# A change to a kernel

A Trainium2 kernel in Tile for eight cores. Each change is traced through the code before it is run; then its result is given, and at the end why.

## The inputs

From the reference program:

~~~python
kernel_name = 'mk_flamingo_gated_d1_seqx_r4_00dab9'
~~~

The reference program's inputs, by name, type and shape, before any split over the cores:

~~~text
x: bfloat16 [4, 512, 512]
ctx_512: bfloat16 [4, 512, 128]
g_xattn: bfloat16 [1]
g_ffn: bfloat16 [1]
L0_xattn_Wq: bfloat16 [512, 512]
L0_xattn_Wkv_expand: bfloat16 [1024, 128]
L0_xattn_Wout: bfloat16 [512, 512]
L0_ffn_w_gating: bfloat16 [2, 512, 2048]
L0_ffn_w_linear: bfloat16 [2048, 512]
~~~

## The kernel

This version passes the check below.

~~~python
import numpy as np
import ml_dtypes
import concourse.tile as tile
import concourse.bass as bass
from concourse import mybir
from concourse.masks import make_identity
from concourse.libnrt import ArmIdentity
from concourse.kernels.custom_comms.operand import get_peer_info
ALL = ("core_a", "core_b", "hbm")
BF = mybir.dt.bfloat16
F32 = mybir.dt.float32
U16 = mybir.dt.uint16
I32 = mybir.dt.int32
ALU = mybir.AluOpType
ACT = mybir.ActivationFunctionType
POOL = mybir.EngineType.Pool
SCALE = float(1.0 / np.sqrt(np.float32(32.0)))
EPS = 1e-5
MIN16 = 1.5 * 2.0 ** -6
def input_shard_spec():
    return {
        "x": (("core_a", "core_b"), None, None),
        "ctx_512": (("core_a", "core_b"), None, None),
        "L0_ffn_w_gating": (None, None, ALL),
        "L0_ffn_w_linear": (ALL, None),
    }
def quant_bf16(nc, tmp, out, in_, shape, tag):
    t = tmp.tile([128] + shape, U16, name="qt" + tag)
    m = tmp.tile([128] + shape, BF, name="qm" + tag)
    r = tmp.tile([128] + shape, BF, name="qr" + tag)
    nc.vector.tensor_scalar(out=t[:], in0=in_.bitcast(U16), scalar1=0x7F80, scalar2=0x40,
                            op0=ALU.bitwise_and, op1=ALU.bitwise_or)
    nc.vector.tensor_scalar(out=m[:], in0=t[:].bitcast(BF), scalar1=MIN16, scalar2=16.0,
                            op0=ALU.max, op1=ALU.mult)
    nc.vector.tensor_tensor(out=r[:], in0=in_, in1=m[:], op=ALU.add)
    nc.vector.tensor_tensor(out=out, in0=r[:], in1=m[:], op=ALU.subtract)
def kernel(tc, ins, outs):
    nc = tc.nc
    x, ctx = ins["x"], ins["ctx_512"]
    wq, wkv, wout = ins["L0_xattn_Wq"], ins["L0_xattn_Wkv_expand"], ins["L0_xattn_Wout"]
    wg, wl = ins["L0_ffn_w_gating"], ins["L0_ffn_w_linear"]
    gx, gf = ins["g_xattn"], ins["g_ffn"]
    out = outs[0]
    groups = [list(range(8))]
    pid = nc.sync.partition_id()
    par = nc.sync.snap(pid % 2)
    tri = (np.arange(128)[:, None] <= (2 * np.arange(64)[None, :] + np.arange(2)[:, None, None]))
    mask_d = nc.inline_tensor(np.concatenate([tri, tri], axis=2).astype(ml_dtypes.bfloat16), name="mask_tri")
    with (
        tc.sbuf_pool(name="const", bufs=1) as const,
        tc.sbuf_pool(name="work", bufs=2) as work,
        tc.sbuf_pool(name="qtmp", bufs=2) as qtmp,
        tc.sbuf_pool(name="ffn", bufs=3) as ffn,
        tc.psum_pool(name="ps_t", bufs=2) as ps_t,
        tc.psum_pool(name="ps_a", bufs=2) as ps_a,
        tc.psum_pool(name="ps_s", bufs=2) as ps_s,
        tc.manual_schedule(engines={mybir.EngineType.PE, mybir.EngineType.Activation, mybir.EngineType.DVE}),
    ):
        ctx_sb = const.tile([128, 4, 128], BF, name="ctx_sb")
        nc.scalar.dma_start(out=ctx_sb[:], in_=ctx[0].rearrange("(p k) f -> p k f", p=128))
        wkv_sb = const.tile([128, 8, 128], BF, name="wkv_sb")
        nc.scalar.dma_start(out=wkv_sb[:], in_=wkv.rearrange("(p k) f -> p k f", p=128))
        x_sb = const.tile([128, 2, 512], BF, name="x_sb")
        xv = x[0].rearrange("(b p two) d -> p b two d", p=128, two=2)
        nc.sync.dma_start(out=x_sb[:], in_=xv[:, :, bass.ds(par, 1), :].rearrange("p b o d -> p b (o d)"))
        wq_sb = const.tile([128, 4, 512], BF, name="wq_sb")
        nc.sync.dma_start(out=wq_sb[:], in_=wq.rearrange("(k p) f -> p k f", p=128))
        wg_sb = const.tile([128, 2, 4, 256], BF, name="wg_sb")
        for g in range(2):
            nc.sync.dma_start(out=wg_sb[:, g], in_=wg[g].rearrange("(k p) f -> p k f", p=128))
        mask = const.tile([128, 128], BF, name="mask")
        nc.sync.dma_start(out=mask[:], in_=mask_d[bass.ds(par, 1)].rearrange("o p c -> p (o c)"))
        wout_sb = const.tile([128, 4, 512], BF, name="wout_sb")
        nc.sync.dma_start(out=wout_sb[:], in_=wout.rearrange("(k p) f -> p k f", p=128))
        wl_sb = const.tile([128, 2, 512], BF, name="wl_sb")
        nc.sync.dma_start(out=wl_sb[:], in_=wl.rearrange("(k p) f -> p k f", p=128))
        g_sb = const.tile([128, 2], BF, name="g_sb")
        nc.sync.dma_start(out=g_sb[:, 0:1], in_=gx.rearrange("(o a) -> o a", o=1).to_broadcast((128, 1)))
        nc.sync.dma_start(out=g_sb[:, 1:2], in_=gf.rearrange("(o a) -> o a", o=1).to_broadcast((128, 1)))
        warm = const.tile([128, 512], BF, name="warm")
        nc.vector.memset(warm[:], 0.0)
        neghalf = const.tile([128, 1], F32, name="neghalf")
        nc.gpsimd.memset(neghalf[:], -0.5)
        ident = const.tile([128, 128], BF, name="ident")
        make_identity(nc, ident[:])
        qpad = const.tile([128, 4, 4, 256], BF, name="qpad")
        for g in range(4):
            nc.gpsimd.memset(qpad[:, g].bitcast(F32), 0.0)
        v1 = const.tile([128, 4, 16, 33], BF, name="v1")
        nc.gpsimd.memset(v1[:, :, :, 32:33], 1.0)
        P = [const.tile([128, 16, 256], BF, name="P0"), const.tile([128, 16, 512], BF, name="P1")]
        for b in range(2):
            nc.gpsimd.memset(P[b][:, :, 0:64].bitcast(F32), 0.0)
        warm_e = const.tile([128, 1], F32, name="warm_e")
        nc.scalar.activation(out=warm_e[:], in_=warm[:, 0:1], func=ACT.Exp)
        th = const.tile([128, 2], F32, name="th")
        pw = ps_a.tile([128, 512], F32, name="pa")
        for i in range(7):
            nc.tensor.matmul(pw[:], lhsT=warm[:, 0:128], rhs=warm[:], start=True, stop=True)
        def transposes(srcs):
            pt = ps_t.tile([128, 1024], BF, name="pt")
            for i, s in enumerate(srcs):
                nc.tensor.transpose(pt[:, i * 128:(i + 1) * 128], s, ident[:])
            return pt
        def layernorm_stats(src, name):
            st = work.tile([128, 6], F32, name=name + "st")
            mv = work.tile([128, 2], F32, name=name + "mv")
            rstd = work.tile([128, 1], F32, name=name + "rs")
            nc.vector.bn_stats(out=st[:], in_=src)
            nc.vector.bn_aggr(out=mv[:], in_=st[:])
            ve = work.tile([128, 1], F32, name=name + "ve")
            nc.vector.tensor_scalar(out=ve[:], in0=mv[:, 1:2], scalar1=EPS, scalar2=None, op0=ALU.add)
            nc.gpsimd.tensor_tensor(out=rstd[:], in0=ve[:], in1=neghalf[:], op=ALU.pow)
            return mv[:, 0:1], rstd[:]
        kT = const.tile([128, 4, 512], BF, name="kT")
        wqT = const.tile([128, 4, 512], BF, name="wqT")
        woutT = const.tile([128, 4, 512], BF, name="woutT")
        xnT = const.tile([128, 4, 256], BF, name="xnT")
        ctxT = const.tile([128, 512], BF, name="ctxT")
        wkvT = const.tile([128, 1024], BF, name="wkvT")
        def kproj(g):
            pk = ps_a.tile([128, 512], F32, name="pa")
            nc.tensor.matmul(pk[:], lhsT=wkvT[:, g * 128:(g + 1) * 128], rhs=ctxT[:], start=True, stop=True)
            nc.scalar.copy(out=kT[:, g, :], in_=pk[:])
        def vproj(k):
            pv = ps_a.tile([128, 512], F32, name="pa")
            nc.tensor.matmul(pv[:], lhsT=ctxT[:, k * 128:(k + 1) * 128], rhs=wkvT[:, 512:1024], start=True, stop=True)
            nc.scalar.copy(out=v1[:, k, :, 0:32], in_=pv[:].rearrange("p (h d) -> p h d", d=32))
        def wT(dst, src, i, copy):
            pt = transposes([src[:, o, (i + j) * 128:(i + j + 1) * 128] for j in range(2) for o in range(4)])
            copy(out=dst[:, i:i + 2, :].rearrange("p i o -> p (i o)"), in_=pt[:])
        def qproj(g):
            pq = ps_a.tile([128, 512], F32, name="pa")
            for i in range(4):
                nc.tensor.matmul(pq[:, :256], lhsT=wqT[:, i, g * 128:(g + 1) * 128], rhs=xnT[:, i, :],
                                 start=(i == 0), stop=(i == 3))
            qT = work.tile([128, 256], BF, name="qT")
            nc.scalar.copy(out=qT[:], in_=pq[:, :256])
            for h in range(4):
                rows = slice(32 * h, 32 * h + 32)
                nc.vector.tensor_copy(out=qpad[rows, g, h, :], in_=qT[rows, :])
        def mask_mul(dst, n):
            nc.vector.tensor_tensor(out=dst[:, :, 64:192], in0=dst[:, :, 64:192],
                                    in1=mask[:].unsqueeze(1).to_broadcast((128, n, 128)), op=ALU.mult)
        def scores0(g):
            s = ps_s.tile([128, 1024], F32, name="s")
            for h in range(4):
                o = (h // 2) * 512 + (h % 2) * 192
                nc.tensor.matmul(s[:, o:o + 64], lhsT=kT[:, g, 128:256], rhs=qpad[:, g, h, 64:128],
                                 start=True, stop=True)
                nc.tensor.matmul(s[:, o + 64:o + 192], lhsT=kT[:, g, 0:128], rhs=qpad[:, g, h, 0:128],
                                 start=True, stop=True)
            dst = P[0][:, 4 * g:4 * g + 4]
            nc.scalar.activation(
                out=dst[:, :, 64:256].rearrange("p (b h) c -> p b h c", b=2),
                in_=s[:].rearrange("p (b c) -> p b c", b=2)[:, :, :384].rearrange("p b (h c) -> p b h c", h=2),
                func=ACT.Exp, scale=SCALE)
        def mask0(g):
            mask_mul(P[0][:, 4 * g:4 * g + 4], 4)
        def scores1(i):
            g, hp = i // 2, i % 2
            s = ps_s.tile([128, 1024], F32, name="s")
            for j in range(2):
                h, o = 2 * hp + j, 512 * j
                for kb, c, q0, n in ((3, 0, 192, 64), (2, 64, 128, 128), (1, 192, 128, 128), (0, 320, 128, 128)):
                    nc.tensor.matmul(s[:, o + c:o + c + n], lhsT=kT[:, g, kb * 128:(kb + 1) * 128],
                                     rhs=qpad[:, g, h, q0:q0 + n], start=True, stop=True)
            nc.scalar.activation(out=P[1][:, 2 * i:2 * i + 2, 64:512],
                                 in_=s[:].rearrange("p (b c) -> p b c", b=2)[:, :, :448], func=ACT.Exp, scale=SCALE)
        def mask1(i):
            mask_mul(P[1][:, 2 * i:2 * i + 2], 2)
        at = [const.tile([128, 16, 32], BF, name=f"at{b}") for b in range(2)]
        rec = const.tile([128, 2, 16], F32, name="rec")
        def av(b, half):
            n = 2 * b + 2
            po = ps_a.tile([128, 512], F32, name="pa")
            pov = po[:, :264].rearrange("p (h c) -> p h c", c=33)
            for h8 in range(8):
                hh = half * 8 + h8
                for j in range(n):
                    nc.tensor.matmul(pov[:, h8, :], lhsT=P[b][:, hh, j * 128:(j + 1) * 128],
                                     rhs=v1[:, n - 1 - j, hh, :], start=(j == 0), stop=(j == n - 1))
            rc = rec[:, b, half * 8:half * 8 + 8]
            nc.vector.reciprocal(out=rc.unsqueeze(2), in_=pov[:, :, 32:33])
            nc.vector.tensor_tensor(out=at[b][:, half * 8:half * 8 + 8, :], in0=pov[:, :, 0:32],
                                    in1=rc.unsqueeze(2).to_broadcast((128, 8, 32)), op=ALU.mult)
        attnT = const.tile([128, 2, 512], BF, name="attnT")
        x1 = const.tile([128, 2, 512], F32, name="x1")
        xqT = const.tile([128, 2, 512], BF, name="xqT")
        xqs = {}
        def at_transpose(b):
            atf = at[b][:].rearrange("p h d -> p (h d)")
            pt = transposes([atf[:, i * 128:(i + 1) * 128] for i in range(4)])
            nc.vector.tensor_copy(out=attnT[:, b, :], in_=pt[:, :512])
        def outproj(b):
            pa = ps_a.tile([128, 512], F32, name="pa")
            for i in range(4):
                nc.tensor.matmul(pa[:], lhsT=attnT[:, b, i * 128:(i + 1) * 128], rhs=woutT[:, i, :],
                                 start=(i == 0), stop=(i == 3))
            nc.vector.scalar_tensor_tensor(out=x1[:, b, :], in0=pa[:], scalar=th[:, 0:1], in1=x_sb[:, b, :],
                                           op0=ALU.mult, op1=ALU.add)
            xqs[b] = layernorm_stats(x1[:, b, :], "l2")
        def round_x(b):
            mean, rstd = xqs[b]
            xn = work.tile([128, 512], F32, name="xn2")
            nc.vector.tensor_scalar(out=xn[:], in0=x1[:, b, :], scalar1=mean, scalar2=rstd,
                                    op0=ALU.subtract, op1=ALU.mult)
            t = work.tile([128, 512], I32, name="x2t")
            nc.vector.tensor_scalar(out=t[:], in0=xn[:].bitcast(I32), scalar1=0x7F800000, scalar2=0x00400000,
                                    op0=ALU.bitwise_and, op1=ALU.bitwise_or)
            m = work.tile([128, 512], F32, name="x2m")
            nc.vector.tensor_scalar(out=m[:], in0=t[:].bitcast(F32), scalar1=MIN16, scalar2=2.0 ** 20,
                                    op0=ALU.max, op1=ALU.mult)
            r = work.tile([128, 512], F32, name="x2r")
            nc.vector.tensor_tensor(out=r[:], in0=xn[:], in1=m[:], op=ALU.add)
            xq = work.tile([128, 512], BF, name="xq")
            nc.vector.tensor_tensor(out=xq[:], in0=r[:], in1=m[:], op=ALU.subtract)
            xqs[b] = xq
        def xq_transpose(b):
            xq = xqs[b]
            pt = transposes([xq[:, i * 128:(i + 1) * 128] for i in range(4)])
            nc.vector.tensor_copy(out=xqT[:, b, :], in_=pt[:, :512])
        wgq = [const.tile([128, 2, 4, 128], BF, name=f"wgq{h}") for h in range(2)]
        wlq = const.tile([128, 1024], BF, name="wlq")
        wga = [const.tile([128, 8, 1024], BF, name=f"wga{h}") for h in range(2)]
        wla = const.tile([128, 8, 1024], BF, name="wla")
        def quant_wg(h, g):
            quant_bf16(nc, qtmp, wgq[h][:, g], wg_sb[:, g, :, h * 128:(h + 1) * 128], [4, 128], "w")
        def quant_wl(i):
            quant_bf16(nc, qtmp, wlq[:, i * 512:(i + 1) * 512].rearrange("p (k f) -> p k f", k=4),
                       wl_sb[:, i, :].rearrange("p (k f) -> p k f", k=4), [4, 128], "w")
        pt = transposes([ctx_sb[:, k, :] for k in range(4)])
        nc.scalar.copy(out=ctxT[:].rearrange("f (p k) -> f p k", k=4),
                       in_=pt[:, :512].rearrange("f (k p) -> f p k", k=4))
        pt = transposes([wkv_sb[:, k, :] for k in range(8)])
        nc.scalar.copy(out=wkvT[:].rearrange("f (p k) -> f p k", k=8),
                       in_=pt[:].rearrange("f (k p) -> f p k", k=8))
        kproj(0)
        kproj(1)
        stats = [layernorm_stats(x_sb[:, b, :], "l1") for b in range(2)]
        xns = []
        for b in range(2):
            xn = work.tile([128, 512], BF, name="xn")
            nc.vector.tensor_scalar(out=xn[:], in0=x_sb[:, b, :], scalar1=stats[b][0], scalar2=stats[b][1],
                                    op0=ALU.subtract, op1=ALU.mult)
            xns.append(xn)
        for b in range(2):
            pt = transposes([xns[b][:, i * 128:(i + 1) * 128] for i in range(4)])
            nc.vector.tensor_copy(out=xnT[:, :, b * 128:(b + 1) * 128],
                                  in_=pt[:, :512].rearrange("p (i c) -> p i c", i=4))
        kproj(2)
        kproj(3)
        wT(wqT, wq_sb, 0, nc.vector.tensor_copy)
        wT(wqT, wq_sb, 2, nc.scalar.copy)
        vproj(0)
        vproj(1)
        qproj(0)
        quant_wg(0, 0)
        qproj(1)
        scores0(0)
        qproj(2)
        mask0(0)
        scores0(1)
        qproj(3)
        quant_wg(0, 1)
        mask0(1)
        scores0(2)
        vproj(2)
        vproj(3)
        scores0(3)
        mask0(2)
        wT(woutT, wout_sb, 0, nc.vector.tensor_copy)
        mask0(3)
        wT(woutT, wout_sb, 2, nc.vector.tensor_copy)
        av(0, 0)
        scores1(0)
        quant_wg(1, 0)
        av(0, 1)
        nc.scalar.activation(out=th[:], in_=g_sb[:], func=ACT.Tanh)
        scores1(1)
        at_transpose(0)
        mask1(0)
        outproj(0)
        mask1(1)
        scores1(2)
        quant_wg(1, 1)
        scores1(3)
        round_x(0)
        mask1(2)
        mask1(3)
        scores1(4)
        scores1(5)
        xq_transpose(0)
        av(1, 0)
        scores1(6)
        scores1(7)
        mask1(4)
        mask1(5)
        mask1(6)
        mask1(7)
        quant_wl(0)
        quant_wl(1)
        with tc.collective(replica_groups=groups, shared_outs=[wga[0][:], wga[1][:], wla[:]], sems=3) as cc:
            srcs = [wgq[0][:].rearrange("p g k f -> p (g k f)"), wgq[1][:].rearrange("p g k f -> p (g k f)"), wlq[:]]
            dsts = [wga[0], wga[1], wla]
            incs = []
            for i in range(3):
                incs.append(cc.remote_dma_broadcast_einops(dsts[i][:], srcs[i], remote_sem=cc.sems[i],
                                                           repeat="R p f -> S p R f"))
            for i in range(3):
                cc.wait_inc(cc.sems[i], incs[i], acquire=[dsts[i][:]])
        aq = [const.tile([128, 16, 128], BF, name=f"aq{b}") for b in range(2)]
        class Gate:
            def __init__(self, b, u):
                self.b, self.h, self.rr = b, u // 2, u % 2
                self.s = ps_s.tile([128, 1024], F32, name="s")
            def mm(self, *js):
                for j in js:
                    w = wga[self.h][:, 4 * self.rr + j, :].rearrange("p (g k f) -> p g k f", g=2, k=4)
                    for g in range(2):
                        o = g * 512 + j * 128
                        for k in range(4):
                            nc.tensor.matmul(self.s[:, o:o + 128], lhsT=w[:, g, k, :],
                                             rhs=xqT[:, self.b, k * 128:(k + 1) * 128],
                                             start=(k == 0), stop=(k == 3))
                return self
            def gelu(self):
                ge = work.tile([128, 512], BF, name="ge")
                nc.scalar.activation(out=ge[:], in_=self.s[:, 0:512], func=ACT.Gelu_apprx_tanh)
                self.a = ffn.tile([128, 512], BF, name="a")
                nc.vector.tensor_tensor(out=self.a[:], in0=self.s[:, 512:1024], in1=ge[:], op=ALU.mult)
                return self
            def quant(self):
                c = 8 * self.h + 4 * self.rr
                quant_bf16(nc, qtmp, aq[self.b][:, c:c + 4, :].rearrange("p c t -> p (c t)"), self.a[:], [512], "a")
        o_sb = [const.tile([128, 512], BF, name=f"o{b}") for b in range(2)]
        def down(b, c0, n):
            py = ps_a.tile([128, 512], F32, name="pa")
            for c in range(16):
                h, r = c // 8, c % 8
                nc.tensor.matmul(py[:, :n], lhsT=aq[b][:, c, :],
                                 rhs=wla[:, r, h * 512 + c0:h * 512 + c0 + n], start=(c == 0), stop=(c == 15))
            nc.vector.scalar_tensor_tensor(out=o_sb[b][:, c0:c0 + n], in0=py[:, :n], scalar=th[:, 1:2],
                                           in1=x1[:, b, c0:c0 + n], op0=ALU.mult, op1=ALU.add)
        u0 = Gate(0, 0).mm(0)
        av(1, 1)
        u0.mm(1)
        at_transpose(1)
        u0.mm(2, 3)
        outproj(1)
        u0.gelu()
        u1 = Gate(0, 1).mm(0, 1, 2, 3).gelu()
        round_x(1)
        u0.quant()
        u1.quant()
        u2 = Gate(0, 2).mm(0, 1)
        xq_transpose(1)
        u2.mm(2, 3).gelu().quant()
        Gate(0, 3).mm(0, 1, 2, 3).gelu().quant()
        for u in range(4):
            Gate(1, u).mm(0, 1, 2, 3).gelu().quant()
        PIECES = [(0, 0, 512), (1, 0, 256), (1, 256, 256)]
        for b, c0, n in PIECES:
            down(b, c0, n)
        recv = [const.tile([128, 4, 2, n], BF, name=f"recv{i}") for i, (b, c0, n) in enumerate(PIECES)]
        outv = out.rearrange("b (k p two) d -> p b k two d", p=128, two=2)
        with tc.collective(replica_groups=groups, shared_outs=[r[:] for r in recv], sems=len(PIECES)) as cc:
            for i, (b, c0, n) in enumerate(PIECES):
                for arm in tc.SwitchCoreId([POOL], n=128):
                    rank = arm.logical % 8
                    dst = next(a for a in map(lambda k: ArmIdentity(k, n=128), range(128))
                               if a.logical == arm.logical - rank)
                    if rank == 0:
                        if i == 0:
                            cc.wait_entry_barrier(synchronizes=[r[:] for r in recv])
                        total = 0
                        for k in range(128):
                            a = ArmIdentity(k, n=128)
                            if a.logical // 8 == arm.logical // 8 and a.logical != arm.logical:
                                total += get_peer_info(a.pa, arm.pa).peer_dma_mask.bit_count()
                        cc.wait_inc(cc.sems[i], total, acquire=[recv[i][:]])
                    else:
                        info = get_peer_info(arm.pa, dst.pa)
                        cc.remote_dma(recv[i][:, rank // 2, rank % 2, :], o_sb[b][:, c0:c0 + n],
                                      remote_sem=cc.sems[i], pid=dst.pa.pnc, routing_id=dst.pa.rid,
                                      dma_engine_mask=info.peer_dma_mask)
                cs = slice(c0, c0 + n)
                with tc.If(pid == 0):
                    nc.sync.dma_start(out=outv[:, 0, b, 0, cs], in_=o_sb[b][:, cs])
                    nc.sync.dma_start(out=outv[:, 0, b, 1, cs], in_=recv[i][:, 0, 1, :])
                    for bb in range(1, 4):
                        nc.sync.dma_start(out=outv[:, bb, b, :, cs], in_=recv[i][:, bb, :, :])
~~~

## The check

Each version is built for the chip and then run in the instruction-level simulator with its race detector on. The run must end, and the outputs must be finite and agree with the reference within bounds. A version can fail by a data race, a semaphore race, a deadlock, NaN or inf, wrong values, a read of memory that it has not written, or a refusal by the build. The simulator fills memory that was never written with NaN and refuses most reads of bytes that still belong to an earlier tile. Tile gives a tile its slot at its first write; tiles of one tag take their slots in the order in which the code first writes them, while other ready work may be reordered; a deadlock over slots is found when the kernel is built.

## Change 1, to the kernel above

~~~diff
--- before.py
+++ after.py
@@ -51,6 +51,7 @@
         tc.sbuf_pool(name="work", bufs=2) as work,
         tc.sbuf_pool(name="qtmp", bufs=2) as qtmp,
         tc.sbuf_pool(name="ffn", bufs=3) as ffn,
+        tc.sbuf_pool(name="qts", bufs=4) as qts,
         tc.psum_pool(name="ps_t", bufs=2) as ps_t,
         tc.psum_pool(name="ps_a", bufs=2) as ps_a,
         tc.psum_pool(name="ps_s", bufs=2) as ps_s,
@@ -64,7 +65,8 @@
         xv = x[0].rearrange("(b p two) d -> p b two d", p=128, two=2)
         nc.sync.dma_start(out=x_sb[:], in_=xv[:, :, bass.ds(par, 1), :].rearrange("p b o d -> p b (o d)"))
         wq_sb = const.tile([128, 4, 512], BF, name="wq_sb")
-        nc.sync.dma_start(out=wq_sb[:], in_=wq.rearrange("(k p) f -> p k f", p=128))
+        for k in range(0, 4, 2):
+            nc.sync.dma_start(out=wq_sb[:, k:k + 2], in_=wq.rearrange("(k p) f -> p k f", p=128)[:, k:k + 2])
         wg_sb = const.tile([128, 2, 4, 256], BF, name="wg_sb")
         for g in range(2):
             nc.sync.dma_start(out=wg_sb[:, g], in_=wg[g].rearrange("(k p) f -> p k f", p=128))
@@ -126,7 +128,10 @@
             pv = ps_a.tile([128, 512], F32, name="pa")
             nc.tensor.matmul(pv[:], lhsT=ctxT[:, k * 128:(k + 1) * 128], rhs=wkvT[:, 512:1024], start=True, stop=True)
             nc.scalar.copy(out=v1[:, k, :, 0:32], in_=pv[:].rearrange("p (h d) -> p h d", d=32))
-        def wT(dst, src, i, copy):
+        def wT(dst, src, g, copy):
+            pt = transposes([src[:, g, i * 128:(i + 1) * 128] for i in range(4)])
+            copy(out=dst[:, :, g * 128:(g + 1) * 128], in_=pt[:, :512].rearrange("p (i o) -> p i o", i=4))
+        def wT2(dst, src, i, copy):
             pt = transposes([src[:, o, (i + j) * 128:(i + j + 1) * 128] for j in range(2) for o in range(4)])
             copy(out=dst[:, i:i + 2, :].rearrange("p i o -> p (i o)"), in_=pt[:])
         def qproj(g):
@@ -134,8 +139,10 @@
             for i in range(4):
                 nc.tensor.matmul(pq[:, :256], lhsT=wqT[:, i, g * 128:(g + 1) * 128], rhs=xnT[:, i, :],
                                  start=(i == 0), stop=(i == 3))
-            qT = work.tile([128, 256], BF, name="qT")
+            qT = qts.tile([128, 256], BF, name="qT")
             nc.scalar.copy(out=qT[:], in_=pq[:, :256])
+            return qT
+        def qpads(g, qT):
             for h in range(4):
                 rows = slice(32 * h, 32 * h + 32)
                 nc.vector.tensor_copy(out=qpad[rows, g, h, :], in_=qT[rows, :])
@@ -188,33 +195,54 @@
         x1 = const.tile([128, 2, 512], F32, name="x1")
         xqT = const.tile([128, 2, 512], BF, name="xqT")
         xqs = {}
-        def at_transpose(b):
+        def at_transpose(b, half):
             atf = at[b][:].rearrange("p h d -> p (h d)")
-            pt = transposes([atf[:, i * 128:(i + 1) * 128] for i in range(4)])
-            nc.vector.tensor_copy(out=attnT[:, b, :], in_=pt[:, :512])
-        def outproj(b):
-            pa = ps_a.tile([128, 512], F32, name="pa")
-            for i in range(4):
-                nc.tensor.matmul(pa[:], lhsT=attnT[:, b, i * 128:(i + 1) * 128], rhs=woutT[:, i, :],
-                                 start=(i == 0), stop=(i == 3))
-            nc.vector.scalar_tensor_tensor(out=x1[:, b, :], in0=pa[:], scalar=th[:, 0:1], in1=x_sb[:, b, :],
-                                           op0=ALU.mult, op1=ALU.add)
-            xqs[b] = layernorm_stats(x1[:, b, :], "l2")
+            pt = transposes([atf[:, i * 128:(i + 1) * 128] for i in (2 * half, 2 * half + 1)])
+            nc.vector.tensor_copy(out=attnT[:, b, half * 256:half * 256 + 256], in_=pt[:, :256])
+        pas = {}
+        def outproj(b, half):
+            if half == 0:
+                pas[b] = [ps_a.tile([128, 512], F32, name="pa") for _ in range(2)]
+                xqs[b] = work.tile([128, 2, 6], F32, name="l2st")
+            for c in range(2):
+                for i in (2 * half, 2 * half + 1):
+                    nc.tensor.matmul(pas[b][c][:, :256], lhsT=attnT[:, b, i * 128:(i + 1) * 128],
+                                     rhs=woutT[:, i, c * 256:c * 256 + 256], start=(i == 0), stop=(i == 3))
+                if half == 1:
+                    cs = slice(c * 256, c * 256 + 256)
+                    nc.vector.scalar_tensor_tensor(out=x1[:, b, cs], in0=pas[b][c][:, :256], scalar=th[:, 0:1],
+                                                   in1=x_sb[:, b, cs], op0=ALU.mult, op1=ALU.add)
+            if half == 1:
+                for c in range(2):
+                    nc.vector.bn_stats(out=xqs[b][:, c, :], in_=x1[:, b, c * 256:c * 256 + 256])
+                mv = work.tile([128, 2], F32, name="l2mv")
+                ve = work.tile([128, 1], F32, name="l2ve")
+                rstd = work.tile([128, 1], F32, name="l2rs")
+                nc.vector.bn_aggr(out=mv[:], in_=xqs[b][:].rearrange("p c s -> p (c s)"))
+                nc.vector.tensor_scalar(out=ve[:], in0=mv[:, 1:2], scalar1=EPS, scalar2=None, op0=ALU.add)
+                nc.gpsimd.tensor_tensor(out=rstd[:], in0=ve[:], in1=neghalf[:], op=ALU.pow)
+                xqs[b] = mv[:, 0:1], rstd[:]
         def round_x(b):
             mean, rstd = xqs[b]
             xn = work.tile([128, 512], F32, name="xn2")
-            nc.vector.tensor_scalar(out=xn[:], in0=x1[:, b, :], scalar1=mean, scalar2=rstd,
-                                    op0=ALU.subtract, op1=ALU.mult)
             t = work.tile([128, 512], I32, name="x2t")
-            nc.vector.tensor_scalar(out=t[:], in0=xn[:].bitcast(I32), scalar1=0x7F800000, scalar2=0x00400000,
-                                    op0=ALU.bitwise_and, op1=ALU.bitwise_or)
             m = work.tile([128, 512], F32, name="x2m")
-            nc.vector.tensor_scalar(out=m[:], in0=t[:].bitcast(F32), scalar1=MIN16, scalar2=2.0 ** 20,
-                                    op0=ALU.max, op1=ALU.mult)
             r = work.tile([128, 512], F32, name="x2r")
-            nc.vector.tensor_tensor(out=r[:], in0=xn[:], in1=m[:], op=ALU.add)
             xq = work.tile([128, 512], BF, name="xq")
-            nc.vector.tensor_tensor(out=xq[:], in0=r[:], in1=m[:], op=ALU.subtract)
+            H = [slice(0, 256), slice(256, 512)]
+            for cs in H:
+                nc.vector.tensor_scalar(out=xn[:, cs], in0=x1[:, b, cs], scalar1=mean, scalar2=rstd,
+                                        op0=ALU.subtract, op1=ALU.mult)
+            for cs in H:
+                nc.vector.tensor_scalar(out=t[:, cs], in0=xn[:, cs].bitcast(I32), scalar1=0x7F800000,
+                                        scalar2=0x00400000, op0=ALU.bitwise_and, op1=ALU.bitwise_or)
+            for cs in H:
+                nc.vector.tensor_scalar(out=m[:, cs], in0=t[:, cs].bitcast(F32), scalar1=MIN16, scalar2=2.0 ** 20,
+                                        op0=ALU.max, op1=ALU.mult)
+            for cs in H:
+                nc.vector.tensor_tensor(out=r[:, cs], in0=xn[:, cs], in1=m[:, cs], op=ALU.add)
+            for cs in H:
+                nc.vector.tensor_tensor(out=xq[:, cs], in0=r[:, cs], in1=m[:, cs], op=ALU.subtract)
             xqs[b] = xq
         def xq_transpose(b):
             xq = xqs[b]
@@ -230,11 +258,12 @@
             quant_bf16(nc, qtmp, wlq[:, i * 512:(i + 1) * 512].rearrange("p (k f) -> p k f", k=4),
                        wl_sb[:, i, :].rearrange("p (k f) -> p k f", k=4), [4, 128], "w")
         pt = transposes([ctx_sb[:, k, :] for k in range(4)])
-        nc.scalar.copy(out=ctxT[:].rearrange("f (p k) -> f p k", k=4),
-                       in_=pt[:, :512].rearrange("f (k p) -> f p k", k=4))
+        nc.vector.tensor_copy(out=ctxT[:].rearrange("f (p k) -> f p k", k=4),
+                              in_=pt[:, :512].rearrange("f (k p) -> f p k", k=4))
         pt = transposes([wkv_sb[:, k, :] for k in range(8)])
-        nc.scalar.copy(out=wkvT[:].rearrange("f (p k) -> f p k", k=8),
-                       in_=pt[:].rearrange("f (k p) -> f p k", k=8))
+        wkvTv = wkvT[:].rearrange("f (p k) -> f p k", k=8)
+        ptv = pt[:].rearrange("f (k p) -> f p k", k=8)
+        nc.scalar.copy(out=wkvTv[:, 0:64, :], in_=ptv[:, 0:64, :])
         kproj(0)
         kproj(1)
         stats = [layernorm_stats(x_sb[:, b, :], "l1") for b in range(2)]
@@ -244,56 +273,67 @@
             nc.vector.tensor_scalar(out=xn[:], in0=x_sb[:, b, :], scalar1=stats[b][0], scalar2=stats[b][1],
                                     op0=ALU.subtract, op1=ALU.mult)
             xns.append(xn)
-        for b in range(2):
+        def xn_transpose(b):
             pt = transposes([xns[b][:, i * 128:(i + 1) * 128] for i in range(4)])
             nc.vector.tensor_copy(out=xnT[:, :, b * 128:(b + 1) * 128],
                                   in_=pt[:, :512].rearrange("p (i c) -> p i c", i=4))
+        nc.scalar.copy(out=wkvTv[:, 64:128, :], in_=ptv[:, 64:128, :])
+        xn_transpose(0)
         kproj(2)
+        wT(wqT, wq_sb, 0, nc.scalar.copy)
+        xn_transpose(1)
         kproj(3)
-        wT(wqT, wq_sb, 0, nc.vector.tensor_copy)
+        wT(wqT, wq_sb, 1, nc.vector.tensor_copy)
+        qt0 = qproj(0)
+        quant_wg(0, 0)
         wT(wqT, wq_sb, 2, nc.scalar.copy)
+        qt1 = qproj(1)
+        qpads(0, qt0)
+        wT(wqT, wq_sb, 3, nc.vector.tensor_copy)
+        qt2 = qproj(2)
+        scores0(0)
+        qpads(1, qt1)
+        qt3 = qproj(3)
+        scores0(1)
+        quant_wg(0, 1)
         vproj(0)
+        qpads(2, qt2)
+        mask0(0)
+        scores0(2)
         vproj(1)
-        qproj(0)
-        quant_wg(0, 0)
-        qproj(1)
-        scores0(0)
-        qproj(2)
-        mask0(0)
-        scores0(1)
-        qproj(3)
-        quant_wg(0, 1)
+        qpads(3, qt3)
         mask0(1)
-        scores0(2)
-        vproj(2)
-        vproj(3)
         scores0(3)
+        wT2(woutT, wout_sb, 0, nc.vector.tensor_copy)
+        av(0, 0)
         mask0(2)
-        wT(woutT, wout_sb, 0, nc.vector.tensor_copy)
-        mask0(3)
-        wT(woutT, wout_sb, 2, nc.vector.tensor_copy)
-        av(0, 0)
         scores1(0)
-        quant_wg(1, 0)
-        av(0, 1)
+        wT2(woutT, wout_sb, 2, nc.vector.tensor_copy)
+        at_transpose(0, 0)
         nc.scalar.activation(out=th[:], in_=g_sb[:], func=ACT.Tanh)
         scores1(1)
-        at_transpose(0)
+        mask0(3)
+        av(0, 1)
+        outproj(0, 0)
+        scores1(2)
+        quant_wg(1, 0)
+        scores1(3)
+        at_transpose(0, 1)
+        outproj(0, 1)
+        scores1(4)
         mask1(0)
-        outproj(0)
         mask1(1)
-        scores1(2)
-        quant_wg(1, 1)
-        scores1(3)
+        mask1(2)
         round_x(0)
-        mask1(2)
+        scores1(5)
         mask1(3)
-        scores1(4)
-        scores1(5)
-        xq_transpose(0)
         av(1, 0)
         scores1(6)
         scores1(7)
+        vproj(2)
+        vproj(3)
+        xq_transpose(0)
+        quant_wg(1, 1)
         mask1(4)
         mask1(5)
         mask1(6)
@@ -345,9 +385,11 @@
         u0 = Gate(0, 0).mm(0)
         av(1, 1)
         u0.mm(1)
-        at_transpose(1)
+        at_transpose(1, 0)
+        at_transpose(1, 1)
         u0.mm(2, 3)
-        outproj(1)
+        outproj(1, 0)
+        outproj(1, 1)
         u0.gelu()
         u1 = Gate(0, 1).mm(0, 1, 2, 3).gelu()
         round_x(1)
~~~

### Trace

1. The hunks, in order.
 - New pool `qts`, bufs=4; tag `qT` moves there from `work`.
 - The `wq_sb` load becomes two DMAs, k 0:2 and 2:4.
 - `wT` now handles one output block g with 4 transposes; the old form becomes `wT2`.
 - `qproj` returns `qT`; `qpads` does the copies into `qpad`.
 - `at_transpose` and `outproj` are halved; two `pa` tiles are held between halves; `l2st` becomes [128,2,6].
 - `round_x` works on column halves.
 - The `ctxT` copy moves to VectorE; the `wkvT` copy is split 0:64 and 64:128.
 - The main order of calls is rearranged, with `vproj(2)`, `vproj(3)` moved late.
 - The tail calls both halves of the b=1 transpose and projection.

2. Space. Const tiles of 256 bytes and over: the inputs, mask, warm and ident give 20992; adding `qpad` 8192, `v1` 4224 and P 24576 gives 57984. `kT`, `wqT`, `woutT`, `xnT`, `ctxT`, `wkvT` add 17408, for 75392. `at`, `attnT`, `x1`, `xqT` add 10240; `wgq` and `wlq` 6144; `wga` and `wla` 49152; `aq` 8192; `o` 2048; `recv` 8192+4096+4096. The sum is 167552. `work` holds four 2048-byte tiles plus `xn`, `xq` and `ge` at 1024 each, twice: 22528. `qtmp` is 6×1024×2 = 12288, `ffn` 3072, `qts` 2048. That makes 207488. Small tiles at 32-byte padding: const 256, l1 256, l2 (3×32+64)×2 = 320, giving 208320. Against about 208 KiB, about 4500 bytes remain. It fits.

3. `wkvT` split: is a column read before its copy? `wkvTv[:, 0:64, :]` covers columns p*8+k, so 0..511. `kproj(0..3)` reads `g*128:(g+1)*128`, at most column 511. `vproj` reads 512:1024, written by the second copy, which stands before every `vproj`. The wkv `pt` occupies one of two ps_t slots, and its last read is issued before `xn_transpose(0)`, which can use the slot of the ctx `pt`. Nothing circular arises.

4. `wT`. For g=0, i=0..3 transposes `src[:, 0, i*128:...]` into `pt` columns i*128, and the copy lands in `dst[:, i, 0:128]`. The old form put `src[:, o, i]` at `dst[:, i, o*128]`, which is the same place. `qproj(0)` reads `wqT[:, i, 0:128]` for all i, ready after `wT(...,0,...)`. Blocks 1, 2 and 3 each precede `qproj(1)`, `(2)` and `(3)`. The two `wq_sb` DMAs cover k=0,1 and k=2,3, so all four blocks are loaded.

5. `qT`: four tiles for four slots, so no reuse. `qpads(g)` comes before `scores0(g)` for g=0,1,2,3 in the new order. The row slices start at 0, 32, 64, 96 on both sides, one quadrant each.

6. `outproj(0, 0)` takes two `pa` slots, both of the tag. Does anything ask for `pa` before `outproj(0, 1)`? Between them stand `scores1(2)`, `quant_wg(1, 0)`, `scores1(3)`, `at_transpose(0, 1)`, which use tags `s` and `pt`. None takes `pa`. The b=1 halves are adjacent. The two `pa` tiles are 2048 bytes, a bank each, so the start of c=1 does not clear the bits of c=0; half 1 accumulates with start False. The Trainium skill's PSUM page limits the clear to the bank of the output.

7. Statistics: two groups of 6 from 256 columns each, passed to `bn_aggr` as 12 values with equal counts, so the mean and variance cover 512 columns. `round_x` halves write both column ranges at each stage before the next reads them.

8. Batch-block 0 attention. `av(0, 0)` has n=2 and reads `v1[:, 1]` and `v1[:, 0]`; `vproj(0)` and `vproj(1)` are above it. Heads 0..7 need `scores0(0)`, `(1)`, `mask0(0)`, `(1)`, all above. `av(0, 1)` comes after `mask0(2)`, `mask0(3)`. `at_transpose(0, 0)` takes columns 0:256, heads 0..7. `woutT` is complete before `outproj(0, 0)`.

9. Batch-block 1: who writes `v1` before `av(1, 0)`? Here n=4 and `rhs=v1[:, n - 1 - j, hh, :]`. For h8=0, j=0 reads `v1[:, 3, 0, 0:33]`, j=1 reads block 2, j=2 block 1, j=3 block 0; a middle head hh=4 repeats this, and hh=7 ends it. Writers of `v1`: the memset fills only `[:, :, :, 32:33]`, and `vproj(k)` fills `v1[:, k, :, 0:32]`. The new order is `mask1(3)`, `av(1, 0)`, `scores1(6)`, `scores1(7)`, `vproj(2)`, `vproj(3)`.

10. Could scheduling rescue it? PE and Activation are under `manual_schedule`, and dependencies are traced in code order, so the later copy into blocks 2 and 3 is a write after read of the `av` matmuls. The read therefore comes first, ordered. No race follows; the bytes `v1[:, 3, 0..7, 0:32]` and `v1[:, 2, 0..7, 0:32]` simply have no writer by then. `v1` is a const tile with its own slot, already given by the memset, so the bytes are not another tile's.

11. Consequence. The fill of unwritten memory is NaN, so the first matmul of `av(1, 0)` streams NaN into `pov[:, 0, 0:32]`. Column 32 stays finite, so `rec` is finite, but `at[1][:, 0:8, :]` becomes NaN, then `attnT`, `x1[:, 1]` and the output. `av(1, 1)` comes after the collective and reads written blocks.

12. Forecast: the read of blocks 2 and 3 of `v1` ahead of `vproj(2)` and `vproj(3)` is certain on every schedule, and no other place fails. It is a read of unwritten bytes inside a tile that owns its slot, and those bytes hold NaN, so it should show as NaN on the way; a report as an unwritten read is the nearest alternative.

Verdict before the run: it produces NaN or inf (chance of passing: 3 in 100).

### Result

The version read memory that it had not written, or went out of bounds.

~~~text
concourse.bass_interp.WorkerFailure: Worker process crashed during simulation: 1 (exit code 1), 2 (exit code 1), 3 (exit code 1), 4 (exit code 1), 5 (exit code 1), 6 (exit code 1), 7 (exit code 1), 8 (exit code 1)
Worker 1 raised RuntimeError: Attempt to read data for sbuf tensor v1_157 (id: 19) accessed memory that's partially uninitialized
(The other workers' errors are in this exception's `raised`, and on stderr.)
~~~

## Trying a fix

Step 9 found this fault: `v1_157` in the message is the tile `v1`, and its uninitialized part is columns 0:32 of blocks 2 and 3, read by `av(1, 0)` before `vproj(2)` and `vproj(3)`. Both calls must come first, outside the span where `outproj` holds both `pa` slots.

~~~diff
--- before.py
+++ after.py
@@ -328,9 +328,9 @@
         scores1(5)
         mask1(3)
+        vproj(2)
+        vproj(3)
         av(1, 0)
         scores1(6)
         scores1(7)
-        vproj(2)
-        vproj(3)
         xq_transpose(0)
         quant_wg(1, 1)
~~~

All four blocks of `v1` now have their copies before `av(1, 0)` and `av(1, 1)`. The new place follows `outproj(0, 1)`, whose two `pa` tiles are then read out, so the two projections find slots; no tile is added. The remaining risk is a fault that the crash hid, such as values shifted by the statistics over two groups of 256 columns. The order of the other calls traces clean, so a pass is likely. Chance of passing: 91 in 100.

The patched version passed the check.

The run confirms that with `vproj(2)` and `vproj(3)` above `av(1, 0)` no unwritten read remains and that nothing else fails the check; the patched version was not run on a chip. The patch cures the fault. It gives up only the deferral of the two projections past `av(1, 0)`, `scores1(6)` and `scores1(7)`; they still come later than in the first version. No hunk was tested alone.

## Why change 1 failed

The deciding rule is the check's own: a matmul like those of `av(1, 0)` may not read memory that nothing has written, and a tile that is partly written counts as unwritten in the rest. Before the change all four `vproj` calls stood above every `av`, so both the b=0 and the b=1 reads found full operands.

A chip would be harmed (not run): by the code, attention of b=1, heads 0 to 7, would use whatever bytes lay in blocks 2 and 3.

The trace in hindsight. The forecast had the right cause but the wrong kind of failure: it named NaN, and the run stopped at the unwritten read. Step 9 decided the case by listing the writers of `v1` before `av(1, 0)`.

Step 11 is false in "the first matmul of `av(1, 0)` streams NaN", and in the spread of NaN to `at[1]`, `attnT`, `x1` and the output that it draws from it: the simulator refused the read first. Step 12 is false in "it should show as NaN on the way"; what the run reported is what that step kept only as "the nearest alternative".

One detail of step 6 is loose: `quant_wg(1, 0)` uses the `qtmp` tags, not `s` or `pt`, but it takes no `pa` either. The failing run stopped at the fault and could not test what follows it. The patched version ran to the end with the two `pa` tiles, the halved statistics and the split copies in place, which agrees with step 12's "no other place fails".

To carry over. When a reordering moves a producer call, list every block index its consumers read, here `n - 1 - j` for b=1, and check that each full operand is written earlier in code order. A memset of one column does not make the rest of the operand written, and this simulator refuses such a read by a matmul like those of `av(1, 0)` before any NaN spreads.
